# A change to a kernel

A Trainium2 kernel in Tile. Each change is traced through the code before it is run; then its result is given, and at the end why.

## The inputs

The reference program's inputs, by name, type and shape:

~~~text
x: float32 [16, 192, 64, 64]
L0_conv_m0: float32 [192, 3, 1]
L0_conv_m1: float32 [192, 3, 3]
L0_conv_m2: float32 [192, 3, 3]
L0_conv_m3: float32 [192, 1, 3]
L0_conv_b0: float32 [192, 3, 1]
L0_conv_b1: float32 [192, 3, 1]
L0_conv_b2: float32 [192, 3, 1]
L0_conv_b3: float32 [192, 1, 1]
L0_conv_f0: float32 [192, 3, 1]
L0_conv_f1: float32 [192, 3, 1]
L0_conv_f2: float32 [192, 3, 1]
L1_conv_W: float32 [192, 960]
L1_conv_b: float32 [192]
L2_conv_x_proj_weight: float32 [4, 38, 192]
L2_conv_dt_projs_weight: float32 [4, 192, 6]
L2_conv_dt_projs_bias: float32 [4, 192]
L2_conv_A_logs: float32 [768, 16]
L2_conv_Ds: float32 [768]
L3_conv_w3: float32 [192, 1, 3, 3]
L3_conv_w5: float32 [192, 1, 5, 5]
L3_conv_wh: float32 [192, 1, 1, 7]
L3_conv_wv: float32 [192, 1, 7, 1]
L3_conv_pw: float32 [192, 192]
L3_conv_gamma: float32 [192]
L3_conv_beta: float32 [192]
~~~

## The kernel

This version passes the check below. Parts that the changes do not touch are left out, as marked.

~~~python
from contextlib import ExitStack
import numpy as np
import concourse.bass as bass
import concourse.tile as tile
from concourse import mybir
from concourse.bass import ds
from concourse.masks import make_identity
from concourse._compat import with_exitstack
F32 = mybir.dt.float32
BF16 = mybir.dt.bfloat16
AF = mybir.ActivationFunctionType
ALU = mybir.AluOpType
AX = mybir.AxisListType
PSUM = bass.MemoryType.PSUM
DRAM = bass.MemoryType.DRAM
P = 128
C = 192
NT = 3
HW = 64
L = HW * HW
BLOCKS = [(0, 0), (1, 0), (0, 1), (1, 1), (2, 1), (1, 2), (2, 2)]
INTO = [[(n, ji) for n, (ji, jo) in enumerate(BLOCKS) if jo == j] for j in range(NT)]
NG = 6
GR = 96
K, N, R = 4, 16, 6
LC = 1024
NC_ = L // LC
ORDER = (1, 3, 0, 2)
RD = 2 * R
# ... lines 30 to 44 left out
class _Engines:
    def __init__(self, tc, in_order):
        nc = tc.nc
        of = (lambda e: _InOrder(tc, e)) if in_order else (lambda e: e)
        self.pe, self.act, self.dve = of(nc.tensor), of(nc.scalar), of(nc.vector)
        self.gps, self.sp = of(nc.gpsimd), of(nc.sync)
# ... lines 51 to 53 left out
    def later(self, call):
        if self.in_order:
            self._later.append(call)
# ... lines 57 to 66 left out
TANH = "exp_and_others"
SOFTPLUS = "softplus"
SIGMOID = "sigmoid_and_others"
@with_exitstack
def conv_preact_kernel(ctx: ExitStack, tc: tile.TileContext, a: dict):
    nc = tc.nc
    x_in = a["x"]
    out = a["out"]
    npair = x_in.shape[0]
    def row_tiles(ap):
        return ap.rearrange("(j p) l -> p j l", p=P)
    dram = ctx.enter_context(tc.tile_pool(name="dram", bufs=1, space=DRAM))
    x1_d = dram.tile([NT * P, L], F32, name="x1_d")
    S = HW + 6
    x3_d = dram.tile([npair, NT, P, S, S], F32, name="x3_d")
    y0_d = dram.tile([npair, P, L], F32, name="y0_d")
    z_d = dram.tile([npair, NT * P, L], F32, name="z_d")
    zstat_d = dram.tile([npair, P, NT * 2], F32, name="zstat_d")
# ... lines 85 to 90 stand in the diff
    BP = 96
    pick = const.tile([BP, 2 * N], BF16, name="pick")
    pick_mix = const.tile([BP, N, 2, 64], BF16, name="pick_mix")
    for part in range(3):
        rows = slice(32 * part, 32 * part + 32)
        nc.vector.tensor_copy(pick[rows, :], ident[rows, rows])
    for half in range(2):
        nc.vector.tensor_copy(
            pick_mix[:, :, half, :],
            pick[:, N * half : N * half + N].unsqueeze(2).to_broadcast([BP, N, 64]),
        )
    def load(name, shape, pool=const):
        t = pool.tile(shape, F32, name="t_" + name, tag="t_" + name)
        nc.sync.dma_start(out=t, in_=a[name])
        return t
    grp = load("grp", [P, len(BLOCKS), P])
    dtw = const.tile([32 + RD, K, NT, P], F32, name="t_dtw")
    for r in (0, 32):
        nc.sync.dma_start(out=dtw[r : r + RD], in_=a["dtw"])
    dtb = load("dtb", [P, K, NT])
    a_neg = load("alog", [P, K, NT, N])
    dsk = load("dsk", [P, K, NT])
    b1c = load("b1c", [P, NT])
# ... lines 114 to 131 left out
    nc.vector.tensor_tensor(dsk[:, 0, :], dsk[:, 0, :], dsk[:, 1, :], ALU.add)
    nc.vector.tensor_tensor(dsk[:, 2, :], dsk[:, 2, :], dsk[:, 3, :], ALU.add)
    nc.vector.tensor_tensor(dsk[:, 0, :], dsk[:, 0, :], dsk[:, 2, :], ALU.add)
    def exp_and_ln():
        tc.keep_in_program_order(nc.scalar.preload_act_table_set("natural_log_exp_and_others"))
    def softplus(o, v, pool, shape, bias=0.0):
        rows = shape[0]
        e = pool.tile([P] + shape[1:], F32, name="sp_e", tag="sp_e")[:rows]
        w1 = pool.tile([P] + shape[1:], F32, name="sp_w", tag="sp_w")[:rows]
        ln = pool.tile([P] + shape[1:], F32, name="sp_l", tag="sp_l")[:rows]
        nc.scalar.activation(e, v, AF.Abs, bias=bias)
        nc.scalar.activation(o, v, AF.Relu, bias=bias)
        nc.scalar.activation(e, e, AF.Exp, scale=-1.0)
        nc.scalar.activation(ln, e, AF.Ln, bias=1.0)
        nc.vector.tensor_scalar(w1, e, 1.0, -1.0, ALU.add, ALU.add)
        nc.gpsimd.tensor_tensor(e, e, w1, ALU.subtract)
        nc.gpsimd.tensor_tensor(ln, ln, e, ALU.add)
        nc.gpsimd.tensor_tensor(o, o, ln, ALU.add)
# ... lines 150 to 153 left out
    def input_stats(i, E, pool, bufs, ahead, rest):
        got = {}
        def load(u):
            if u < 8 * NT:
                j, c = divmod(u, 8)
                got[u] = pool.tile([P, 512], F32, name="f0x", tag="f0x", bufs=bufs)
                E.sp.dma_start(out=got[u], in_=row_tiles(x_in[i])[:, j, 512 * c : 512 * c + 512])
        for u in range(ahead):
            load(u)
        for u in range(8 * NT):
            for _ in range(rest):
                yield "l0"
            def stats(x=got.pop(u), j=u // 8, c=u % 8):
# ... lines 167 to 170 left out
    with tc.tile_pool(name="prep", bufs=1) as prep, tc.tile_pool(
        name="prep_ps", bufs=2, space=PSUM
    ) as pps, tc.tile_pool(name="f0", bufs=1) as f0:
        m12 = load("m12", [GR, 2, NG, GR], prep)
        m3 = load("m3", [GR, NG, 32], prep)
        mask12 = load("mask12", [GR, GR], prep)
        m0r = load("m0r", [GR, NG], prep)
        b012 = load("b012", [GR, 3, NG], prep)
        b3c = load("b3c", [P, NT], prep)
        f012 = load("f012", [GR, 3, NG], prep)
        w12 = prep.tile([GR, 2, NG, GR], F32, name="w12")
        w3 = prep.tile([GR, NG, 32], F32, name="w3")
        softplus(w12, m12, prep, [GR, 2, NG, GR])
        softplus(w3, m3, prep, [GR, NG, 32])
        softplus(sp0, m0r, prep, [GR, NG])
        nc.vector.tensor_tensor(
            w12.rearrange("p i g m -> p (i g) m"),
            w12.rearrange("p i g m -> p (i g) m"),
            mask12.unsqueeze(1).to_broadcast([GR, 2 * NG, GR]),
            ALU.mult,
        )
        nc.vector.tensor_tensor(
            w3, w3, mask12[:, 0:32].unsqueeze(1).to_broadcast([GR, NG, 32]), ALU.mult
        )
        nc.scalar.activation(tf, f012, AF.Tanh)
        for s, off in ((0, -0.5), (1, 0.5)):
            nc.vector.scalar_tensor_tensor(
                bias0[:, :, s], sp0, off, b012[:, 0, :], ALU.mult, ALU.add
            )
        for i, (src, dst) in enumerate(((bias0, bias1), (bias1, bias2))):
            for g in range(NG):
                pb = pps.tile([GR, 2], F32, name="pb", tag="pb")
                nc.tensor.matmul(pb, w12[:, i, g, :], src[:, g, :], start=True, stop=True)
                nc.vector.tensor_scalar(
                    dst[:, g, :], pb, b012[:, i + 1, g : g + 1], None, ALU.add
                )
        for j in range(NT):
# ... lines 208 to 213 left out
            nc.vector.tensor_scalar(bias3[:, j, :], pb3, b3c[:, j : j + 1], None, ALU.add)
        l0m = load("l0m", [P, NT, 24], prep)
        l0f = load("l0f", [P, NT, 9], prep)
        softplus(soft_r, l0m, prep, [P, NT, 24])
        nc.scalar.activation(tanh_r, l0f, AF.Tanh)
        m1_r = soft_r[:, :, 3:12].rearrange("p j (i k) -> p j i k", k=3)
        part = prep.tile([P, NT, 9], F32, name="l0p")
        part_v = part.rearrange("p j (i k) -> p j i k", k=3)
        def over_first(o, v):
            nc.vector.tensor_tensor(
                part_v, m1_r, v.unsqueeze(2).to_broadcast([P, NT, 3, 3]), ALU.mult
            )
            nc.vector.tensor_reduce(o, part_v, AX.X, ALU.add)
        nc.vector.tensor_tensor(
            mix_r.rearrange("p j (i k) -> p j i k", k=3),
            m1_r,
            tanh_r[:, :, 0:3].unsqueeze(2).to_broadcast([P, NT, 3, 3]),
# ... lines 231 to 233 left out
        for s, off in ((0, -0.5), (1, 0.5)):
            nc.vector.scalar_tensor_tensor(
                bias0_r[:, :, s, :], soft_r[:, :, 0:3], off, bias_r[:, :, 0:3], ALU.mult, ALU.add
            )
            over_first(bias1_r[:, :, s, :], bias0_r[:, :, s, :])
            nc.vector.tensor_tensor(
                bias1_r[:, :, s, :], bias1_r[:, :, s, :], bias_r[:, :, 3:6], ALU.add
            )
        wm = prep.tile([P, NG, P + GR], F32, name="wm")
        wt = prep.tile([GR, NG, 2 * P], F32, name="wt")
        nc.vector.memset(wt[:, :, P : P + GR], 0.0)
        def product(name, m, n, left_t, right):
            o = prep.tile([P, P], F32, name=name, tag=name, bufs=2)[:m, :n]
# ... lines 247 to 251 left out
        for g in range(NG):
            for _ in range(4):
                next(early)
            w1, w2 = w12[:, 0, g, :], w12[:, 1, g, :]
            w1_t = product("w1_t", GR, GR, w1, ident[:GR, :GR])
            w2_t = product("w2_t", GR, GR, w2, ident[:GR, :GR])
            into = prep.tile([GR, P], F32, name="into", tag="into", bufs=2)
            nc.vector.tensor_scalar(into[:, :GR], ident[:GR, :GR], tf[:, 0, g : g + 1], None, ALU.mult)
# ... lines 260 to 265 left out
            for o, n, m in ((0, GR, w1), (GR, GR, w12_), (2 * GR, 32, w123)):
# ... lines 267 to 269 left out
        for _ in early:
            pass
        nc.sync.dma_start(out=wm_d, in_=wm)
        nc.sync.dma_start(out=wt_d, in_=wt)
        w3x3 = load("w3x3", [P, NT, 3, 3], prep)
        w5x5 = load("w5x5", [P, NT, 5, 5], prep)
        w1x7 = load("w1x7", [P, NT, 7], prep)
        w7x1 = load("w7x1", [P, NT, 7], prep)
        nc.vector.memset(wc, 0.0)
        nc.vector.tensor_copy(wc[:, :, 1:6, 1:6], w5x5)
        for part, w in (
            (wc[:, :, 2:5, 2:5], w3x3),
            (wc[:, :, 3, :], w1x7),
            (wc[:, :, :, 3], w7x1),
        ):
            nc.vector.tensor_tensor(part, part, w, ALU.add)
        for j in range(NT):
            diag = prep.tile([P, AHEAD_PE, P], F32, name="diag", tag="diag", bufs=1)
            many = PE_TAPS if j else AHEAD_PE
            for t, (ty, tx) in enumerate(TAPS[:many]):
                nc.gpsimd.tensor_scalar(
# ... lines 291 to 296 stand in the diff
                return dram.tile(shape, dtype, name=f"{name}{n}")
            self.x2 = d("x2_d", [NT * P, L])
            self.b = d("b_d", [P, L])
            self.c = d("c_d", [P, L])
            self.dt = d("dt_d", [K * RD, L])
            self.bp = d("bp_d", [K, BP, L], BF16)
            self.cp = d("cp_d", [2 * 2 * N, L])
            self.dtp = d("dtp_d", [2 * RD, L])
            self.gm = const.tile([P, NT], F32, name=f"gm{n}")
            self.rstd = const.tile([P, NT], F32, name=f"rstd{n}")
            self.std = const.tile([P, NT], F32, name=f"std{n}")
    sets = [Made(n) for n in range(2)]
    x_gm = [const.tile([P, NT], F32, name=f"x_gm{n}") for n in range(2)]
    x_rstd = [const.tile([P, NT], F32, name=f"x_rstd{n}") for n in range(2)]
    over = ctx.enter_context(tc.tile_pool(name="over", bufs=1))
    X = over.tile([P, S, S], F32, name="X")
    Xt = over.tile([P, L], F32, name="Xt")
    zst = over.tile([P, NT, 8, 6], F32, name="zst")
    zmv = over.tile([P, NT, 2], F32, name="zmv")
    inside = slice(3, 3 + HW)
    nc.gpsimd.memset(X, 0.0)
    def rows_of(at, n):
        return X[:, 3 + at // HW : 3 + (at + n) // HW, inside]
    def image(ap):
        return ap.rearrange("p (h w) -> p h w", w=HW)
    def columns(ap):
        return ap.rearrange("p (h w) -> p w h", w=HW)
    def normalise(eng, o, v, gm, rstd, j):
        eng.tensor_scalar(o, v, gm[:, j : j + 1], rstd[:, j : j + 1], ALU.subtract, ALU.mult)
    def on_scalar(E, o, v, less, rstd, j):
        E.act.activation(o, v, AF.Identity, bias=less[:, j : j + 1])
        E.act.activation(o, o, AF.Copy, scale=rstd[:, j : j + 1])
# ... lines 329 to 334 stand in the diff
            return self._pool.tile([P, 512], F32, name=name, tag=f"ps{which}")
    def group_norm(E, st, stat, ps, gm, rstd, tiles=range(NT), aside=None, std=None):
        m = len(tiles)
        mv = stat.tile([P, NT, 2], F32, name="mv", tag="mv")
        mean = stat.tile([P, NT], F32, name="mean", tag="mean")
        d2 = stat.tile([P, NT], F32, name="d2", tag="d2")
        half = stat.tile([P, NT], F32, name="half", tag="half")
        aside = E.in_order if aside is None else aside
        small = E.gps if aside else E.dve
        small.memset(half, -0.5)
        for j in tiles:
            E.dve.bn_aggr(mv[:, j, :], st[:, j, :, :].rearrange("p c s -> p (c s)"))
        mean, d2, half, mv = mean[:, :m], d2[:, :m], half[:, :m], mv[:, :m, :]
        gm, rstd = gm[:, :m], rstd[:, :m]
        if aside:
            E.act.copy(mean, mv[:, :, 0])
        else:
            E.dve.tensor_copy(mean, mv[:, :, 0])
        def mean_of(src):
            s = ps("gn_sum")
            for jo in tiles:
                into = [x for x in INTO[jo] if x[1] in tiles]
                for n, (b, ji) in enumerate(into):
                    E.pe.matmul(
                        s[:, jo : jo + 1],
                        grp[:, b, :],
                        src[:, ji : ji + 1],
# ... lines 362 to 367 left out
        if aside:
            E.act.activation(gm, s, AF.Copy, scale=1.0 / 6.0)
        else:
            E.dve.tensor_scalar(gm, s, 1.0 / 6.0, None, ALU.mult)
        small.tensor_tensor(d2, mean, gm, ALU.subtract)
        small.tensor_tensor(d2, d2, d2, ALU.mult)
        small.tensor_tensor(d2, d2, mv[:, :, 1], ALU.add)
        yield
        s = yield from mean_of(d2)
        if aside:
            E.act.activation(d2, s, AF.Copy, scale=1.0 / 6.0)
            E.gps.tensor_scalar(d2, d2, 1e-5, None, ALU.add)
        else:
            E.dve.tensor_scalar(d2, s, 1.0 / 6.0, 1e-5, ALU.mult, ALU.add)
        E.gps.tensor_tensor(rstd, d2, half, ALU.pow)
        if std is not None:
            E.gps.tensor_tensor(std, d2, rstd, ALU.mult)
    def along(main, side):
        for y in main:
            next(side, None)
            yield y
        yield from side
    def front(i, o, E, ps, deep, closing=None):
        with tc.tile_pool(name="f_st", bufs=1) as stat:
            sts = [stat.tile([P, NT, 8, 6], F32, name=f"fst{n}") for n in range(2)]
            gm1, rstd1 = (stat.tile([P, NT], F32, name=f"f{n}1") for n in ("gm", "rstd"))
            g0, r0 = x_gm[i % 2], x_rstd[i % 2]
            first = lambda: group_norm(E, x_st, stat, ps, g0, r0)
            side = iter(())
            if deep:
                yield from first()
            with tc.tile_pool(name="f0", bufs=1) as pool:
                if not deep:
                    gn = first()
                    if closing is not None:
                        side = closing(E, ps, pool)
                        for _ in range(3):
                            next(side)
                            next(gn, None)
                            yield
                    yield from gn
                yield from along(layer0(i, E, ps, deep, sts[0], g0, r0), side)
            yield from group_norm(E, sts[0], stat, ps, gm1, rstd1)
            yield
            with tc.tile_pool(name="f0", bufs=1) as pool:
                side = input_stats(i + 1, E, pool, 4, 2, 10) if deep else iter(())
                yield from along(layer1(o, E, ps, deep, sts[1], gm1, rstd1), side)
            yield from group_norm(E, sts[1], stat, ps, o.gm, o.rstd, std=o.std)
            yield
            yield from project(o, E, ps)
    def layer0(i, E, ps, deep, st, gm, rstd):
        with tc.tile_pool(name="l0w", bufs=1) as w_, tc.tile_pool(name="l0x", bufs=3) as xk, tc.tile_pool(
            name="l0", bufs=2
        ) as wk, tc.tile_pool(name="l0t", bufs=1) as tk:
            less = w_.tile([P, NT], F32, name="less")
            E.act.activation(less, gm, AF.Copy, scale=-1.0)
            wm = w_.tile([P, NG, P + GR], F32, name="wms")
            wt = w_.tile([GR, NG, 2 * P], F32, name="wts")
# ... lines 426 to 429 left out
            def tail_of(ci, lu, x, sg):
                j, c = divmod(ci, 8)
                E.gps.tensor_tensor(sg, lu[:, 0, :], lu[:, 1, :], ALU.add)
# ... lines 433 to 436 left out
                E.gps.tensor_tensor(lu, lu, sg.unsqueeze(1).to_broadcast([P, 2, 512]), ALU.mult)
# ... lines 438 to 442 left out
                E.act.activation(lu, lu, AF.Sigmoid, scale=-1.0)
                yield
                E.gps.tensor_tensor(sg, lu[:, 1, :], lu[:, 0, :], ALU.subtract)
# ... lines 446 to 450 left out
                E.gps.tensor_scalar(sg, sg, 1e-6, None, ALU.max)
                E.gps.tensor_tensor(x, x, sg, ALU.add)
                for _ in range(3):
                    yield
                E.later(lambda: E.dve.bn_stats(st[:, j, c, :], x))
                E.sp.dma_start(out=row_tiles(x1_d)[:, j, 512 * c : 512 * c + 512], in_=x)
                yield
            def stream(chunks, no):
                xs, xns, m0s, lus, tails = {}, {}, {}, {}, []
                def load(at):
                    if at < len(chunks):
                        ci = chunks[at]
                        j, c = divmod(ci, 8)
                        xs[ci] = xk.tile([P, 512], F32, name="l0_x", tag=f"l0_x{no}")
                        E.sp.dma_start(
                            out=xs[ci], in_=row_tiles(x_in[i])[:, j, 512 * c : 512 * c + 512]
                        )
                def norm(at):
                    if at < len(chunks):
                        ci = chunks[at]
                        xns[ci] = wk.tile([P, 512], F32, name="l0_xn", tag=f"l0_xn{no}")
                        on_scalar(E, xns[ci], xs[ci], less, rstd, ci // 8)
                units = [(ci, q) for ci in chunks for q in range(4)]
                def x_rows(u):
                    if u < len(units):
                        ci, q = units[u]
                        m0s[u] = wk.tile([P, 2, 512], F32, name="m0", tag=f"m0{no}")
                        for r in range(0, P, 32):
                            E.sp.dma_start(
                                out=m0s[u][r : r + 32, :, :],
                                in_=xns[ci][32 * q : 32 * q + 32, :]
                                .unsqueeze(1)
                                .to_broadcast([32, 2, 512]),
                            )
                def tanh(t, p, b, g, s, **kw):
                    E.table(TANH, SIGMOID)
                    E.act.activation(t, p, AF.Tanh, bias=biases[b][:, g, s : s + 1], **kw)
                def add(o, w, v):
                    E.pe.matmul(o, w, v, start=False, stop=True, skip_group_check=True)
                def out(ci, q, p, s):
                    rows = slice(32 * q, 32 * q + 32)
                    o, b = lus[ci][rows, s, :], bias3[rows, ci // 8, s : s + 1]
                    if deep and s:
                        E.dve.tensor_scalar(o, p[last, :], b, None, ALU.add)
                    else:
                        E.act.activation(o, p[last, :], AF.Identity, bias=b)
                def advance():
                    for g in list(tails):
                        if next(g, tails) is tails:
                            tails.remove(g)
                def first(u, s):
                    if u < len(units):
# ... lines 503 to 505 left out
                        tanh(v, v, 0, g, s, scale=sp0[:, g : g + 1])
                def close(before):
                    if before is not None:
                        ci, q, g, ba, t2 = before
                        for s in (1, 0):
                            add(ba[s], wt[:, g, P:], t2[:, s, :])
                            out(ci, q, ba[s], s)
                        if q == 3:
                            sg = tk.tile([P, 512], F32, name="sg", tag=f"sg{no}")
                            tails.append(tail_of(ci, lus.pop(ci), xs.pop(ci), sg))
# ... lines 516 to 518 left out
                norm(0)
# ... lines 520 to 526 left out
                for u, (ci, q) in enumerate(units):
# ... lines 528 to 530 left out
                    m0 = m0s.pop(u)
# ... lines 532 to 537 left out
                    ba = [ps(f"p{s}", 2 * no + s) for s in range(2)]
# ... lines 539 to 544 left out
                    if q == 2 and not late:
                        norm(at + 1)
                    yield "l0"
                    for s in (1, 0):
                        advance()
                        E.pe.matmul(ba[s], wm[:, g, GR:], m0[:, s, :], start=True, stop=True)
                        add(ba[s], wt[:, g, :P], t1[:, s, :])
# ... lines 552 to 555 left out
                        if late and s == 0:
                            norm(at + 1)
                        if q == 3 and s == 0:
                            xns.pop(ci)
# ... lines 560 to 566 left out
            def on_vector(chunks, no):
                bufs = lambda name, shape, n: wk.tile(shape, F32, name=name, tag=f"{name}_{no}", bufs=n)
                xs, xns, lus, tails = {}, {}, {}, []
# ... lines 570 to 574 left out
                def load(at):
                    if at < len(chunks):
                        j, c = divmod(chunks[at], 8)
                        xs[at] = bufs("v_x", [P, 512], 3)
                        E.sp.dma_start(
                            out=xs[at], in_=row_tiles(x_in[i])[:, j, 512 * c : 512 * c + 512]
                        )
                def begin_half(u):
                    if u < len(halves):
                        (ci, s), at = halves[u], u // 2
                        j = ci // 8
                        if s == 0:
                            xns[at] = bufs("v_xn", [P, 512], 2)
                            on_scalar(E, xns[at], xs[at], less, rstd, j)
                        x = xns[at]
# ... lines 590 to 592 left out
                        for k in range(3):
                            E.act.activation(
                                h[:, k, :],
                                x,
                                AF.Identity,
                                bias=bias1_r[:, j, s, k : k + 1],
                                scale=lin_r[:, j, k : k + 1],
                            )
                            E.act.activation(
# ... lines 602 to 604 left out
                                bias=bias0_r[:, j, s, k : k + 1],
                                scale=soft_r[:, j, k : k + 1],
                            )
                def madd(o, v, f, w):
                    E.dve.scalar_tensor_tensor(o, v, f, w, ALU.mult, ALU.add)
                def sum_of(o, vs, at, j, b):
                    f = [soft_r[:, j, at + k : at + k + 1] for k in range(3)]
                    E.dve.tensor_scalar(o, vs[:, 0, :], f[0], bias_r[:, j, b : b + 1], ALU.mult, ALU.add)
                    for k in (1, 2):
                        madd(o, vs[:, k, :], f[k], o)
                def advance():
                    for g in 2 * tails:
                        if g in tails and next(g, tails) is tails:
# ... lines 618 to 623 left out
                for u, (ci, s) in enumerate(halves):
                    j, at = ci // 8, u // 2
                    t, h = ts.pop(u), hs.pop(u)
# ... lines 627 to 662 left out
                    if s == 1:
                        xns.pop(at)
                        tails.append(tail_of(ci, lus.pop(at), xs.pop(at), bufs("v_sg", [P, 512], 1)))
                    advance()
                    yield "l0"
                while tails:
                    yield "l0"
                    advance()
                yield
            mine = VECTOR_CHUNKS if deep else 0
            streams = [stream(list(range(n, 8 * NT - mine, 2)), n) for n in range(2)] if deep else [
                stream(list(range(8 * NT)), 0)
            ]
            if deep:
                streams.append(on_vector(list(range(8 * NT - mine, 8 * NT)), 2))
            while streams:
                kind = None
                for g in list(streams):
                    kind = next(g, streams)
                    if kind is streams:
                        streams.remove(g)
                if streams:
                    yield kind
# ... lines 686 to 730 stand in the diff
                yield
            def advance():
                for g in list(after):
# ... lines 734 to 748 stand in the diff
                            E.pe.matmul(
                                p,
                                w1[:, b, s, :],
                                xps[c][:, ji, 1 + dy : 9 + dy, 1 + dx : 65 + dx],
                                start=(n == 0),
                                stop=(n == last),
# ... lines 755 to 780 stand in the diff
                    for j in range(NT):
                        E.sp.dma_start(
                            out=xns[c][:, j, :],
# ... lines 784 to 797 stand in the diff
                for g in list(after):
                    if next(g, after) is after:
# ... lines 800 to 814 stand in the diff
                            p, proj[:, j, d0 : d0 + m], xns[c][:, j, :], start=(j == 0), stop=(j == NT - 1)
# ... lines 816 to 827 stand in the diff
        with tc.tile_pool(name="sp1", bufs=1) as one, tc.tile_pool(name="sp2", bufs=2) as two:
            nat = one.tile([P, L], F32, name="nat")
            E.sp.dma_start(out=nat[0:64, :], in_=o.b[0:64, :])
            E.sp.dma_start(out=nat[64:128, :], in_=o.c[0:64, :])
            bts, dts = {}, {}
            def load(m):
                if m < NC_:
                    bts[m] = two.tile([P, LC], F32, name="bt")
                    E.sp.dma_start(out=bts[m][64:128, :], in_=o.b[64:128, LC * m : LC * m + LC])
            def load_dt(m):
                if m < NC_:
                    dts[m] = one.tile([2 * RD, LC], F32, name="dtn")
                    E.sp.dma_start(
                        out=dts[m].rearrange("p (h w) -> p h w", w=LC // HW),
                        in_=image(o.dt[: 2 * RD, :])[:, :, 16 * m : 16 * m + 16],
                    )
            small, copy = (E.gps, E.act.copy) if E.in_order else (E.dve, E.dve.tensor_copy)
            load(0)
            load_dt(0)
            for _ in range(5):
                yield "act"
            for m in range(NC_):
                load(m + 1)
                cs = slice(LC * m, LC * m + LC)
                bt = bts.pop(m)
                ct = one.tile([P, LC], F32, name="ct")
                for rows, to in ((slice(0, 64), bt), (slice(64, 128), ct)):
                    (copy if to is ct else E.act.copy)(image(to[rows, :]), columns(nat[rows, :])[:, 16 * m : 16 * m + 16, :])
                    yield "act"
                E.sp.dma_start(out=o.cp[:, cs], in_=ct[64:128, :])
                dt = one.tile([2 * RD, LC], F32, name="dtt")
                copy(image(dt), dts.pop(m).rearrange("p (h w) -> p w h", w=LC // HW))
                for part in range(3):
                    h = one.tile([P, LC], BF16, name="part", tag=f"part{part}")
                    E.act.copy(h, bt)
# ... lines 863 to 868 left out
                    for at, k in enumerate(ORDER):
# ... lines 870 to 875 left out
        sp.dma_start(out=bp, in_=o.bp[k, :, at : at + LC])
        return bp
    def load_dt(sp, o, k, at):
        dt = over.tile([32 + RD, 512], F32, name="dt")
        src, r = (o.dtp, RD * (k // 2)) if k % 2 else (o.dt, RD * (2 + k // 2))
        for h in range(2):
            sp.dma_start(
                out=dt[32 * h : 32 * h + RD, :],
                in_=src[r : r + RD, at + 512 * h : at + 512 * h + 512],
            )
        return dt
    def make_delta(E, v, delta, dt, k, j):
        for h in range(2):
            rows = slice(32 * h, 32 * h + RD)
            E.pe.matmul(
                v[:, 512 * h : 512 * h + 512], dtw[rows, k, j, :], dt[rows, :], start=True, stop=True
            )
        E.table(SOFTPLUS)
        E.act.activation(delta, v, AF.Softplus, bias=dtb[:, k, j : j + 1])
    def load_first(E, o):
        k = ORDER[0]
        xn = over.tile([P, L], F32, name="xn")
        E.sp.dma_start(out=xn, in_=row_tiles(o.x2)[:, 0, :])
        dt = load_dt(E.sp, o, k, 0)
        return xn, load_bp(E.sp, o, k, 0), dt
    def begin(E, o, loaded, psum):
# ... lines 902 to 906 left out
        E.gps.tensor_tensor(image(du), image(delta), columns(xn)[:, : LC // HW, :], ALU.mult)
        return xn, bp, delta, du
    def scans(i, o, p3, st3, begun, nxt, closing):
        E = _Engines(tc, True)
        with ExitStack() as es:
            def pool(name, bufs, **kw):
                return es.enter_context(tc.tile_pool(name=name, bufs=bufs, **kw))
# ... lines 914 to 920 left out
            ps = Banks(pool("l2_ps", 1, space=PSUM), 2)
            todo = []
            for j in range(NT):
                for k in ORDER:
                    for m in range(NC_):
                        todo.append((j, k, (m if k < 2 else NC_ - 1 - m) * LC, m == 0))
            T = len(todo)
            total = T * N
            xns, state, bps, dts, made, ysum = {}, {}, {}, {}, {}, {}
# ... lines 930 to 941 left out
            def load_xn(j):
                if j < NT:
                    xns[j] = over.tile([P, L], F32, name="xn")
                    E.sp.dma_start(out=xns[j], in_=row_tiles(o.x2)[:, j, :])
            less = p3.tile([P, NT], F32, name="less")
            E.act.activation(less, o.gm, AF.Copy, scale=-1.0)
            def norm_xn(j, part, turn):
                if j < NT:
                    v = xns[j][:, LC * part : LC * part + LC]
                    if turn == 0:
                        E.act.activation(v, v, AF.Identity, bias=less[:, j : j + 1])
                    else:
                        E.act.activation(v, v, AF.Copy, scale=o.rstd[:, j : j + 1])
            def load_c(s):
# ... lines 956 to 959 left out
                for b, rows in {
# ... lines 961 to 963 left out
                }[j]:
                    r = row + N * b + n
                    E.sp.dma_start(
                        out=cb[rows, :],
                        in_=src[r : r + 1, at : at + LC].to_broadcast([rows.stop - rows.start, LC]),
                    )
            def step_rest(t):
# ... lines 971 to 973 left out
                make_delta(E, v, delta, dts.pop(t), k, j)
                yield
                du = over.tile([P, LC], F32, name="du", tag="du", bufs=2)
                E.gps.tensor_tensor(image(du), image(delta), seq(xns[j], k, at, LC), ALU.mult)
                made[t] = delta, du
            def decay(s):
# ... lines 980 to 983 left out
                E.act.activation(dA, made[t][0], AF.Exp, scale=a_neg[:, k, j, n : n + 1])
            def spread(s):
# ... lines 986 to 988 left out
                w = [
                    pick[:, n : n + 1].to_broadcast([BP, P]),
                    pick_mix[:, n, :, :].rearrange("p a b -> p (a b)"),
                    pick[:, N + n : N + n + 1].to_broadcast([BP, P]),
# ... lines 993 to 998 left out
            def scan(s):
# ... lines 1000 to 1003 left out
                dA, pbt, cb = dAs.pop(s), pbs.pop(s), cbs.pop(s)
# ... lines 1005 to 1008 left out
                E.dve.tensor_tensor_scan(
                    h[:, flip], dA[:, flip], pbt[:, flip], 0.0 if first else v, ALU.mult, ALU.add
                )
                E.act.copy(v, h[:, 0:1] if back else h[:, LC - 1 : LC])
                E.gps.tensor_tensor(h, h, cb, ALU.mult)
                if n % 4 == 1:
                    E.gps.dma_start(out=h, in_=hs[s - 1], accum_op=ALU.add)
            def add_up(s):
# ... lines 1017 to 1027 left out
                h = hs.pop(s)
                if n % 4 == 1:
                    hs.pop(s - 1)
                if n == 1:
                    ysum[t] = py.tile([P, LC], F32, name="ysum", tag="ysum")
                for c in range(LC // 512):
                    cs = slice(512 * c, 512 * c + 512)
                    E.pe.matmul(
                        ysum[t][:, cs], ident, h[:, cs], start=(n == 1), stop=(n == N - 1)
                    )
                if n == N - 1:
                    if k % 2:
                        E.act.copy(Xt[:, at : at + LC], ysum.pop(t))
                    elif k == 0:
                        E.act.activation(
                            rows_of(at, LC), image(ysum.pop(t)), AF.Identity, bias=o.gm[:, j : j + 1]
                        )
                    else:
                        E.act.copy(rows_of(at, LC), image(ysum.pop(t)))
            def images(t, which, c):
                j, k, at, first = todo[t]
                at += c
                if k == 0:
                    of = [
                        (skip[:, j, :], lambda: xns[j][:, at : at + 512]),
                        (ident, lambda: columns(Xt)[:, at // HW : at // HW + 8, :]),
                    ]
                elif k == 3:
                    of = [(ident, lambda: Xt[:, at : at + 512])]
                elif k == 2:
                    of = [(ident, lambda: rows_of(at, 512))]
# ... lines 1059 to 1061 left out
            def finish(j, c):
# ... lines 1063 to 1066 left out
                r0, r1 = (0 if c == 0 else 3 + 16 * c), (S if c == NC_ - 1 else 19 + 16 * c)
                E.sp.dma_start(out=x3_d[i, j][:, r0:r1, :], in_=X[:, r0:r1, :])
            xns[0], bps[0], *made[0] = begun
# ... lines 1070 to 1077 left out
            E.gps.tensor_tensor(gain, dsk[:, 0, :], o.std, ALU.add)
            for j in range(NT):
                E.act.activation(skip[:, j, :], ident, AF.Copy, scale=gain[:, j : j + 1])
            credit, held = 0, False
            fin = iter(())
            gstep = iter(())
            gm0, rstd0, less0 = (p3.tile([P, NT], F32, name=f"first{n}") for n in range(3))
            now = [0]
            def prepare():
                while now[0] < K * NC_ * 2 + 1:
                    yield
                yield from group_norm(E, st3, p3, ps, gm0, rstd0, range(2))
                E.act.activation(less0[:, 0:1], gm0[:, 0:1], AF.Copy, scale=-1.0)
            def stream():
                if nxt is not None:
                    yield from front(*nxt, E, ps, False, closing)
                    yield from along(split(nxt[1], E), prepare())
                else:
                    with tc.tile_pool(name="f0", bufs=1) as pool:
                        yield from closing(E, ps, pool)
                    yield from prepare()
                with tc.tile_pool(name="f0", bufs=1) as pool:
                    side = input_stats(i + 2, E, pool, 6, 4, 4) if i + 2 < npair else iter(())
                    yield from along(ahead(i, E, ps, less0, rstd0), side)
            fr = stream()
            for s in range(total):
# ... lines 1104 to 1116 left out
                if n == 4:
                    gstep = step_rest(t + 1) if t + 1 < T else iter(())
# ... lines 1119 to 1148 left out
    def ahead(i, E, ps, less, rstd):
        with tc.tile_pool(name="aw", bufs=1) as w_, tc.tile_pool(name="ax", bufs=3) as xk, tc.tile_pool(
            name="ag", bufs=2
        ) as gk, tc.tile_pool(name="am", bufs=3) as mk:
            diag = w_.tile([P, AHEAD_PE, P], F32, name="diag")
            E.sp.dma_start(out=diag, in_=diag_d[:, 0, :, :])
            wins, after = {}, []
            def load(u):
                if u < 8:
                    wins[u] = xk.tile([P, 14, S], F32, name="a_x")
                    E.sp.dma_start(out=wins[u], in_=x3_d[i, 0][:, 8 * u : 8 * u + 14, :])
            def norm(u, turn):
                if u < 8:
                    v = wins[u][:, max(3 - 8 * u, 0) : min(3 + HW - 8 * u, 14), inside]
                    if turn == 0:
                        E.act.activation(v, v, AF.Identity, bias=less[:, 0:1])
                    else:
                        E.act.activation(v, v, AF.Copy, scale=rstd[:, 0:1])
# ... lines 1167 to 1170 left out
            def done(u, p):
                yield
                for tap in TAPS[AHEAD_PE + AHEAD_GP :]:
                    E.later(
                        lambda tap=tap: E.dve.scalar_tensor_tensor(
                            image(p), window(u, tap), factor(tap), image(p), ALU.mult, ALU.add
                        )
                    )
                    yield
                yield
                y = mk.tile([P, 512], F32, name="a_y")
                E.act.copy(y, p)
                E.sp.dma_start(out=y0_d[i][:, 512 * u : 512 * u + 512], in_=y)
                wins.pop(u)
                yield
# ... lines 1186 to 1226 left out
        E.sp.dma_start(out=row_tiles(z_d[i])[:, jo, 1024 * c : 1024 * c + 1024], in_=z)
# ... lines 1228 to 1230 left out
        E.sp.dma_start(out=zstat_d[i], in_=zmv.rearrange("p j s -> p (j s)"))
# ... lines 1232 to 1234 left out
        for n, (b, ji) in enumerate(INTO[jo]):
# ... lines 1236 to 1273 left out
    def layer3(i, st3, o_next):
        E = _Engines(tc, True)
        units = [(c, j) for c in range(4) for j in range(1, NT)]
        own = PE_TAPS + GP_TAPS
        with tc.tile_pool(name="l3s", bufs=1) as stat, tc.tile_pool(name="l3y", bufs=2) as yk, tc.tile_pool(
            name="l3z", bufs=3
        ) as zk, tc.tile_pool(name="l3", bufs=2) as wk, tc.tile_pool(name="l3x", bufs=1) as xk, tc.tile_pool(
            name="l3_pt", bufs=3, space=PSUM
        ) as pt, tc.tile_pool(name="l3_pz", bufs=1, space=PSUM) as pz:
# ... lines 1283 to 1296 left out
            xps = {1: xp1, 2: X}
            gm = stat.tile([P, NT], F32, name="gm")
            rstd = stat.tile([P, NT], F32, name="rstd")
# ... lines 1300 to 1339 left out
            def add_side(u):
                if 0 <= u < len(units):
                    ps, g = pss[u], gs.pop(u)
                    for half in range(2):
                        for r in range(2):
                            rows = slice(64 * r, 64 * r + 64)
# ... lines 1346 to 1373 left out
            def z_act(key):
                c, jo, h = key
                if h == 0:
                    zs[c, jo] = zk.tile([P, 1024], F32, name="z")
# ... lines 1378 to 1424 left out
    def pair(i, q, more, begun, closing):
        with tc.tile_pool(name="st3", bufs=1) as p3:
# ... lines 1427 to 1431 left out
            with tc.tile_pool(name="zl", bufs=2) as pool:
# ... lines 1433 to 1443 left out
    def final(got, pool):
        with tc.tile_pool(name="fin", bufs=1) as fin, tc.tile_pool(
            name="fin_ps", bufs=1, space=PSUM
        ) as fps:
            same = load("same", [P, NT, NT, P], fin)
# ... lines 1449 to 1457 left out
            scale = fin.tile([P, NT], F32, name="scale")
# ... lines 1459 to 1461 left out
            def over_images(src):
                nc.vector.tensor_reduce(acc, src.rearrange("p i j -> p j i"), AX.X, ALU.add)
                ps = fps.tile([P, NT], F32, name="over", tag="over")
# ... lines 1465 to 1474 left out
            ps = over_images(zs[:, :, :, 0])
# ... lines 1476 to 1481 left out
            ps = over_images(dev)
# ... lines 1483 to 1487 left out
            with tc.tile_pool(name="last", bufs=4) as lp:
# ... lines 1489 to 1500 left out
    with tc.tile_pool(name="f_ps", bufs=1, space=PSUM) as ps:
        E0 = _Engines(tc, False)
        for _ in front(0, sets[0], E0, Banks(ps, 8), True):
            pass
        for _ in split(sets[0], E0):
            pass
    with tc.tile_pool(name="b_ps", bufs=1, space=PSUM) as ps:
# ... lines 1508 to 1525 left out
def _layout(v):
# ... lines 1527 to 1561 left out
        of = slice(b * C, (b + 1) * C)
# ... lines 1563 to 1584 left out
    same = (row[:, None] == row[None, :]).astype(f).reshape(NT, P, NT, P)
# ... lines 1586 to 1604 left out
~~~

## The check

Each version is built for the chip and then run in the instruction-level simulator with its race detector on. The run must end, and the outputs must be finite and agree with the reference within bounds. A version can fail by a data race, a semaphore race, a deadlock, NaN or inf, wrong values, a read of memory that it has not written, or a refusal by the build. The simulator fills memory that was never written with NaN and refuses most reads of bytes that still belong to an earlier tile. Tile gives a tile its slot at its first write; tiles of one tag take their slots in the order in which the code first writes them, while other ready work may be reordered; a deadlock over slots is found when the kernel is built. The race detector takes semaphore waits and drains, with what follows from them, as order. Queue order serves between TensorE's matmuls and transposes, except in the row-tile case below; on another engine it does not order a compute instruction's write after an earlier compute instruction's read, whatever the distance. It also counts as data races, when nothing orders them, two engines on one PSUM bank and 32-partition quadrant, reads included; two matmuls from different row tiles of one tiling mode into one bank and quadrant; and two Pool instructions in which different Q7 cores both read or both write the same 16 partitions, the cores being counted from each operand's start partition. A wait on an engine's compute instruction covers its earlier compute instructions. Most reads of SBUF or PSUM bytes last written under another tensor's name are refused, padding included.

## Change 1, to the kernel above

~~~diff
--- before.py
+++ after.py
@@ -85,6 +85,7 @@
     wm_d = dram.tile([P, NG, P + GR], F32, name="wm_d")
     wt_d = dram.tile([GR, NG, 2 * P], F32, name="wt_d")
     diag_d = dram.tile([P, NT, AHEAD_PE, P], F32, name="diag_d")
+    w1sum_d = dram.tile([P, len(BLOCKS), P], F32, name="w1sum_d")
     const = ctx.enter_context(tc.tile_pool(name="const", bufs=1))
     ident = const.tile([P, P], F32, name="ident")
     make_identity(nc, ident)
@@ -291,6 +292,12 @@
                     diag[:, t, :], ident, wc[:, j, ty, tx : tx + 1], None, ALU.mult
                 )
             nc.sync.dma_start(out=diag_d[:, j, :many, :], in_=diag[:, :many, :])
+        w1p = load("w1", [P, len(BLOCKS), 5, P], prep)
+        w1sum = prep.tile([P, len(BLOCKS), P], F32, name="w1sum")
+        nc.gpsimd.tensor_tensor(w1sum, w1p[:, :, 0, :], w1p[:, :, 1, :], ALU.add)
+        for t in (2, 3, 4):
+            nc.gpsimd.tensor_tensor(w1sum, w1sum, w1p[:, :, t, :], ALU.add)
+        nc.sync.dma_start(out=w1sum_d, in_=w1sum)
     class Made:
         def __init__(self, n):
             def d(name, shape, dtype=F32):
@@ -329,6 +336,8 @@
     class Banks:
         def __init__(self, pool, many):
             self._pool, self._turn, self._many = pool, 0, many
+        def same(self):
+            return self._turn
         def __call__(self, name, which=None):
             if which is None:
                 which = self._turn = (self._turn + 1) % self._many
@@ -686,45 +695,58 @@
             yield
     def layer1(o, E, ps, deep, st, gm, rstd):
         with tc.tile_pool(name="l1w", bufs=1) as w_, tc.tile_pool(name="l1x", bufs=2) as xk, tc.tile_pool(
-            name="l1r", bufs=6
+            name="l1r", bufs=4
         ) as rk:
-            w1 = w_.tile([P, len(BLOCKS), 5, P], F32, name="w1s")
-            E.sp.dma_start(out=w1, in_=a["w1"])
-            xps, xrs, after = {}, {}, []
+            w1 = w_.tile([P, len(BLOCKS), 6, P], F32, name="w1s")
+            E.sp.dma_start(out=w1[:, :, :5, :], in_=a["w1"])
+            E.sp.dma_start(out=w1[:, :, 5, :], in_=w1sum_d)
+            b1e = w_.tile([P, NT], F32, name="b1e")
+            xps, after = {}, []
             def rows(c):
                 return max(8 * c - 1, 0), min(8 * c + 9, HW)
             def load(c):
                 if c < 8:
                     r0, r1 = rows(c)
                     xp = xps[c] = xk.tile([P, NT, 10, 66], F32, name="l1_xp")
-                    E.gps.memset(xp[:, :, :, 0:1], 0.0)
-                    E.gps.memset(xp[:, :, :, 65:66], 0.0)
-                    if c == 0:
-                        E.gps.memset(xp[:, :, 0, 1:65], 0.0)
-                    if c == 7:
-                        E.gps.memset(xp[:, :, 9, 1:65], 0.0)
+                    for e in (0, 65):
+                        E.act.copy(xp[:, :, :, e], gm.unsqueeze(2).to_broadcast([P, NT, 10]))
+                    if c in (0, 7):
+                        E.act.copy(
+                            xp[:, :, 9 if c else 0, 1:65], gm.unsqueeze(2).to_broadcast([P, NT, 64])
+                        )
                     for j in range(NT):
                         E.sp.dma_start(
                             out=xp[:, j, r0 - 8 * c + 1 : r1 - 8 * c + 1, 1:65],
                             in_=image(row_tiles(x1_d)[:, j, HW * r0 : HW * r1]),
                         )
-            def load_r(c):
-                if c < 8:
-                    for j in range(NT):
-                        xrs[c, j] = rk.tile([P, 512], F32, name="l1_xr")
-                        E.sp.dma_start(
-                            out=xrs[c, j], in_=row_tiles(x1_d)[:, j, 512 * c : 512 * c + 512]
-                        )
-            def norm(c, j):
-                if c < 8:
-                    r0, r1 = rows(c)
-                    v = xps[c][:, j, r0 - 8 * c + 1 : r1 - 8 * c + 1, 1:65]
-                    normalise(E.gps, v, v, gm, rstd, j)
+            def weights(jo):
+                for b, ji in INTO[jo]:
+                    w = w1[:, b, :, :]
+                    E.act.activation(w, w, AF.Copy, scale=rstd[:, ji : ji + 1])
+                    if ji == jo:
+                        E.gps.tensor_tensor(w1[:, b, 0, :], w1[:, b, 0, :], ident, ALU.add)
+                    yield
+            def constant(jo):
+                s = ps("l1_b")
+                for n, (b, ji) in enumerate(INTO[jo]):
+                    E.pe.matmul(
+                        s[:, 0:1],
+                        w1[:, b, 5, :],
+                        gm[:, ji : ji + 1],
+                        start=(n == 0),
+                        stop=(n == len(INTO[jo]) - 1),
+                    )
+                E.act.activation(
+                    b1e[:, jo : jo + 1], s[:, 0:1], AF.Identity, bias=b1c[:, jo : jo + 1], scale=-1.0
+                )
             def done(c, jo, p):
-                x = xrs.pop((c, jo))
-                yield
-                yield
-                E.dve.scalar_tensor_tensor(x, p, b1c[:, jo : jo + 1], x, ALU.add, ALU.add)
+                x = rk.tile([P, 512], F32, name="l1_r")
+                yield
+                yield
+                if deep:
+                    E.dve.tensor_scalar(x, p, b1e[:, jo : jo + 1], None, ALU.add)
+                else:
+                    E.act.activation(x, p, AF.Identity, bias=b1e[:, jo : jo + 1])
                 yield
                 E.later(lambda: E.dve.bn_stats(st[:, jo, c, :], x))
                 E.sp.dma_start(out=row_tiles(o.x2)[:, jo, 512 * c : 512 * c + 512], in_=x)
@@ -734,15 +756,17 @@
                     if next(g, after) is after:
                         after.remove(g)
             load(0)
-            load_r(0)
             yield
-            for j in range(NT):
-                norm(0, j)
-                yield
+            for _ in weights(0):
+                yield 0.7
+            yield
             for c in range(8):
                 at = 0
                 for jo in range(NT):
-                    p = ps("l1_p")
+                    more = weights(jo + 1) if c == 0 and jo + 1 < NT else iter(())
+                    if c == 0:
+                        constant(jo)
+                    p = ps("l1_p", ps.same() if c == 0 else None)
                     n, last = 0, 5 * len(INTO[jo]) - 1
                     for b, ji in INTO[jo]:
                         for s, (dy, dx) in enumerate(((0, 0), (0, 1), (0, -1), (1, 0), (-1, 0))):
@@ -755,26 +779,24 @@
                             )
                             n += 1
                             at += 1
-                            if at == 4:
+                            if at == 6:
                                 load(c + 1)
-                            if at == 8:
-                                load_r(c + 1)
-                            if at in (15, 20, 25):
-                                norm(c + 1, at // 5 - 3)
+                            if n % 2 == 1:
+                                next(more, None)
                             yield 0.5
                             advance()
                     after.append(done(c, jo, p))
             while after:
-                yield
+                yield 0.5
                 advance()
             yield
     def project(o, E, ps):
         with tc.tile_pool(name="pjw", bufs=1) as w_, tc.tile_pool(name="pjx", bufs=3) as xk:
-            less = w_.tile([P, NT], F32, name="less")
-            E.act.activation(less, o.gm, AF.Copy, scale=-1.0)
             proj = w_.tile([P, NT, 2 * P + K * RD], F32, name="projs")
             E.sp.dma_start(out=proj, in_=a["proj"])
+            less = w_.tile([P, NT], F32, name="less")
             xns = {}
+            outs = ((o.b, 0, P), (o.c, P, P), (o.dt, 2 * P, K * RD))
             def load(c):
                 if c < 8:
                     xns[c] = xk.tile([P, NT, 512], F32, name="pj_x")
@@ -784,14 +806,11 @@
                             in_=row_tiles(o.x2)[:, j, 512 * c : 512 * c + 512],
                         )
             after = []
-            def norm(c, j):
-                if c < 8:
-                    on_scalar(E, xns[c][:, j, :], xns[c][:, j, :], less, o.rstd, j)
-            def done(to, c, m, p):
+            def done(to, at, c, m, p):
                 yield
                 yield
                 r = xk.tile([P, 512], F32, name="pj_r", tag="pj_r")[:m]
-                E.act.copy(r, p)
+                E.act.activation(r, p, AF.Identity, bias=less[:m, at : at + 1])
                 E.sp.dma_start(out=to[:, 512 * c : 512 * c + 512], in_=r)
                 yield
             def advance():
@@ -800,15 +819,25 @@
                         after.remove(g)
             load(0)
             load(1)
-            for _ in range(3):
-                yield
+            yield
             for j in range(NT):
-                norm(0, j)
-                yield
+                E.act.activation(proj[:, j, :], proj[:, j, :], AF.Copy, scale=o.rstd[:, j : j + 1])
+            yield
+            s = ps("pj_b")
+            for at, (to, d0, m) in enumerate(outs):
+                for j in range(NT):
+                    E.pe.matmul(
+                        s[:m, at : at + 1],
+                        proj[:, j, d0 : d0 + m],
+                        o.gm[:, j : j + 1],
+                        start=(j == 0),
+                        stop=(j == NT - 1),
+                    )
+            E.act.activation(less[:, 0:2], s[:, 0:2], AF.Copy, scale=-1.0)
+            E.act.activation(less[: K * RD, 2:3], s[: K * RD, 2:3], AF.Copy, scale=-1.0)
+            yield
             for c in range(8):
-                for at, (to, d0, m) in enumerate(
-                    ((o.b, 0, P), (o.c, P, P), (o.dt, 2 * P, K * RD))
-                ):
+                for at, (to, d0, m) in enumerate(outs):
                     p = ps("pj_p")[:m]
                     for j in range(NT):
                         E.pe.matmul(
@@ -816,12 +845,11 @@
                         )
                         yield 0.57
                         advance()
-                    norm(c + 1, at)
-                    after.append(done(to, c, m, p))
+                    after.append(done(to, at, c, m, p))
                 xns.pop(c)
                 load(c + 2)
             while after:
-                yield
+                yield 0.5
                 advance()
             yield
     def split(o, E):
~~~

### Trace

1. The hunks in order.
- H1: a new DRAM tile `w1sum_d` [128, 7, 128].
- H2: at the end of the `prep` block, `w1p` is loaded, its five taps are added on Pool into `w1sum`, and the sum is stored to `w1sum_d`.
- H3: `Banks.same()` returns `_turn`.
- H4: `layer1` takes six weight planes, scales the weights by `rstd`, pads with `gm`, folds the residual into tap 0, builds `b1e` through a PSUM tile `l1_b`, cuts `l1r` from 6 to 4, and drops `load_r` and `norm`.
- H5: the `layer1` loops change: `weights`, `constant`, `ps.same()`, yield costs.
- H6: `project` scales `proj`, builds the bias `less` through `pj_b`, and drops its `norm`.

2. Arithmetic of layer1. Formerly the result was x + b1 + sum w·(x−gm)·rstd, zero outside the image. Now the planes hold w·rstd and the moving data is raw x. `constant` forms sum over blocks of `w1[:, b, 5, :]`·gm, and `scale=-1.0` with `bias=b1c` gives b1 − sum w·rstd·gm. Plane 5 must be the sum of planes 0 to 4: H2 adds planes 0 and 1, then 2, 3, 4. Does the identity spoil it? It goes only into `w1[:, b, 0, :]`, whose offset is (0, 0), and only where `ji == jo`; plane 5 never sees it. The scale uses the input tile: `rstd[:, ji : ji + 1]` on the partition axis, which is the contraction axis. The algebra holds.

3. Padding. Each border cell must hold gm so that it cancels. Columns 0 and 65 get gm over all 10 rows, corners included. For c=0, rows(0) is (0, 9), so the DMA fills rows 1..9, and the copy fills row 0. For c=3, rows is (23, 33), destination rows 0..9. For c=7, rows is (55, 64), destination rows 0..8, and the copy fills row 9. All 66×10 cells of each tile are written before the matmuls. The sources are [P, 3, 10] and [P, 3, 64] broadcasts matching the destinations; ScalarE reads and writes SBUF.

4. Is `gm` ready at `load(0)`? `front` runs all of `group_norm(..., gm1, rstd1)` before `layer1`. Within it `gm` is written before the second `mean_of` and `rstd` last, by `E.gps.tensor_tensor(rstd, d2, half, ALU.pow)`. Both are written first.

5. Who writes the six planes? `out=w1[:, :, :5, :], in_=a["w1"]` and `out=w1[:, :, 5, :], in_=w1sum_d`; the first `activation(w, w, ...)` reads all six and depends on both DMAs. `w1sum_d` is a tracked DRAM tile written by the store in H2. The Pool adds all start at partition 0, so each core keeps its own 16 partitions; the chain on `w1sum` gets its waits as tracked dependencies.

6. Are the weights complete when used? INTO[0] has blocks 0 and 1, INTO[1] has 2, 3, 4, INTO[2] has 5, 6. `for _ in weights(0)` exhausts the first. At jo=0 there are 10 matmuls; `n % 2 == 1` occurs at 1, 3, 5, 7, 9, so five `next` calls serve three blocks. At jo=1, 15 matmuls give eight calls for two blocks. Each call issues the scaling and the identity add before yielding. `constant(1)` and `constant(2)` therefore find all their planes issued. Planes are scaled once only, since `more` is empty for c > 0 and `w1` is reloaded in each `layer1` call.

7. PSUM reuse. Could `p` and `l1_b` live together in one bank? With `Banks(…, 2)`, `constant(0)` moves `_turn` to 1 and takes `ps1`; `ps.same()` gives 1 again with no yield between, so no other generator can move the turn. `p` is a later tile of the tag, and its first write waits for the release of `s`, whose last reader, the `b1e` activation, is already issued. At jo=1 the bank is `ps0`; at jo=2 it is `ps1` again, and the `done` of jo=0 issued its read at the third `advance` of 15. No slot wait points forward. The Trainium skill's PSUM page says that a start matmul clears bits over the whole bank; the sum in column 0 is finished and read before that.

8. Engine cycle. In the in-order mode PE waits for ACT (`b1e`) and Pool (identity), and ACT waits for PE (`constant`). Each awaited instruction precedes its waiter in code order, so these chains give no cycle. `load(c + 1)` at `at == 6` needs the slot of chunk c−1 of two, whose matmuls are all issued by then.

9. `l1r` of 4. The tile of `done` is first written after two yields. The fifth writer comes about 40 matmuls after the first, well after the first's store and `E.later` call. `E.later` defers `bn_stats` through code partly left out. Could the last `bn_stats` come after `bn_aggr`? After it is queued there remain `yield 0.5` and a plain `yield` before `group_norm`; before the change there were two plain ones. The flush and the credit loop stand in lines left out. The plain `yield` that closes `layer1` still separates them, so the risk is small but not excluded by print. The same lines decide how 0.7 is consumed; 0.5 and 0.57 were already yielded, so a number is accepted.

10. `done` operands: deep uses DVE `tensor_scalar` from PSUM with a [P, 1] scalar; otherwise ScalarE Identity with a pointer bias. The column `b1e[:, jo : jo + 1]` is written by `constant(jo)` at c=0 before any read. Both are legal.

11. `project`. K·RD = 48, so `outs` spans 128, 128, 48 columns of 304. `proj[:, j, :]` is scaled by `o.rstd[:, j]`, on the contraction axis. `s[:m, at]` collects proj·rstd·gm and is negated into `less`. Three groups share one bank: each ends before the next `start=True`, and the PSUM page says that only bits are cleared, not data, so columns 0 and 1 survive. Is any unwritten byte read? Column 2 is written on 48 rows, is copied on `: K * RD`, and is used as `less[:m, at : at + 1]` with m=48. Columns 0 and 1 are written on all 128 rows. No unwritten byte is read.

12. Bank turns in `project`: `pj_b` takes one bank, the next `pj_p` the other, and the second `pj_p` returns after the `less` copies are issued. A unit's `done` reads `p` at the third `advance`, during the next unit's three matmuls, before its bank returns. `pj_x` has 3 slots, and `load(c + 2)` comes after the matmuls of c.

13. Space. `w1s` grows by 7·512 = 3584 bytes per partition, and `l1r` shrinks by 2·2048 = 4096; `b1e` is small. Net it shrinks. `prep` gains 17920 + 3584 = 21504 bytes, but `over`, with `X` of 19600 and `Xt` of 16384, opens only after it closes. The printed `prep` tiles stay far below the limit; the full total cannot be formed.

14. Precision. Raw data minus a folded mean loses a little by cancellation, but operands and accumulation are fp32, and the residual times an identity is carried in fp32 too.

15. Forecast. No fault is met in the printed lines. The riskiest new access is `p` in the bank just used by `l1_b`; it is closed by the one-slot tag together with the `b1e` activation issued inside `constant(jo)` before `ps("l1_p", ps.same() ...)`. The remaining doubt is the unseen flush of `E.later` after the shortened tail. The version is expected to pass.

Verdict before the run: it passes the check (chance of passing: 85 in 100).

### Result

The version passed the check. It also gave the right result on a Trainium2 chip.

## Why change 1 passed

A near version deadlocked:

~~~text
DeadlockException: Deadlock detected!
Tile l1_p_14254 (needed by I-14255, InstMatmult from kernel.py::43) is waiting for a slot of tag 'ps0' of pool 'l2_ps' (bufs=1); all of that tag's slots are held by l1_p_14104.
Tile dt_14282 (needed by I-14283, InstDMACopy from kernel.py::43) is waiting for a slot of tag 'dt' (without tag= or offset=, a tile's tag is its name) of pool 'over' (bufs=1); all of that tag's slots are held by dt_13961.
If the tiles on a line above must be live at the same time, raise bufs= for their tag or give some of them another tag.
  line 1627, in kernel: with tile.TileContext(nc) as tc:
~~~

From that version to this one:

~~~diff
--- before.py
+++ after.py
@@ -337,4 +337,6 @@
         def __init__(self, pool, many):
             self._pool, self._turn, self._many = pool, 0, many
+        def same(self):
+            return self._turn
         def __call__(self, name, which=None):
             if which is None:
@@ -765,5 +767,5 @@
                     if c == 0:
                         constant(jo)
-                    p = ps("l1_p")
+                    p = ps("l1_p", ps.same() if c == 0 else None)
                     n, last = 0, 5 * len(INTO[jo]) - 1
                     for b, ji in INTO[jo]:
~~~

For the first chunk `constant(jo)` takes a bank as well as `p`, while `l2_ps` has only two banks of one slot each: `Banks(pool("l2_ps", 1, space=PSUM), 2)`. `p = ps("l1_p", ps.same() if c == 0 else None)` puts `p` in the bank that `l1_b` used. That bank's only reader, the `b1e` activation, is written before `p`, so the slot wait points backward. Successive `p` tiles then still alternate between the banks. `done` reads the old one at its third advance, while the next one fills the other bank.

The near version called `ps("l1_p")`. Each round then took two turns: `l1_b` always fell on one bank and every `p` of chunk 0 on the other. The next `p` would need the bank of the previous `p`, whose read in `done` is written only after that next tile's third matmul. In the in-order mode PE stands at a slot that only later code frees; that read is on ACT, also kept in order, and ACT likely stands before it at an instruction that needs later PE work, which the message does not show. The message says so: `l1_p_14254` waits for 'ps0' of 'l2_ps', held by `l1_p_14104`. That these are jo 0 and 1, or 1 and 2, is likely; the `dt` line is likely a consequence. That the tag has one slot comes from the message, and that a tile takes it at its first write from the check; that it is freed only after the tile's last access is how Tile releases tiles.

The trace in hindsight. Step 7 decided it: it found both halves, `p` after `l1_b` in one bank and alternation between successive `p` tiles. Step 9 is false where it says "about 40 matmuls after the first". The four units in between hold 15 + 10 + 10 + 15 = 50 matmuls; the larger gap leaves the conclusion standing. Step 7's "moves `_turn` to 1" assumed an unprinted starting turn; the near message, with `l1_p` on 'ps0', fits it. Step 9's doubt about the flush of `E.later` and the new yield values rested on left-out lines; the pass settles it for the simulator and the correct chip result for that run. The total space, left open in step 13, is settled by the build.

To carry over. When a change adds a tile to a rotation of one-slot banks, list which bank each successive tile gets and check that its previous holder's last read is written before the new first write; an extra turn in a two-bank rotation can put every long-lived tile on one bank.
